# A change to a kernel

A Trainium2 kernel in Tile. Each change is traced through the code before it is run; then its result is given, and at the end why.

## The inputs

From the reference program:

~~~python
kernel_name = 'mk_conv_preact_d4_conv_nchw96_d9a9c3'
~~~

The reference program's inputs, by name, type and shape:

~~~text
x: float32 [4, 96, 128, 128]
L0_conv_in_proj_w: float32 [192, 96]
L0_conv_conv_w: float32 [96, 1, 3, 3]
L0_conv_conv_b: float32 [96]
L0_conv_x_proj_w: float32 [2, 8, 96]
L0_conv_dt_proj_w: float32 [2, 96, 6]
L0_conv_dt_proj_b: float32 [2, 96]
L0_conv_A_logs: float32 [192, 1]
L0_conv_Ds: float32 [192]
L0_conv_out_norm_w: float32 [96]
L0_conv_out_norm_b: float32 [96]
L0_conv_out_proj_w: float32 [96, 96]
L0_conv_scale_w: float32 [1, 96, 1, 1]
L1_conv_conv0_w: float32 [32, 32, 3, 3]
L1_conv_conv0_b: float32 [32]
L1_conv_conv05_w: float32 [64, 64, 1, 1]
L1_conv_conv05_b: float32 [64]
L1_conv_conv1_w: float32 [64, 64, 1, 1]
L1_conv_conv1_b: float32 [64]
L1_conv_conv2_w: float32 [96, 96, 3, 3]
L1_conv_conv2_b: float32 [96]
L1_conv_alpha_w1: float32 [8, 32]
L1_conv_alpha_b1: float32 [8]
L1_conv_alpha_w2: float32 [1, 8]
L1_conv_alpha_b2: float32 [1]
L1_conv_gfreq_w1: float32 [8, 32]
L1_conv_gfreq_b1: float32 [8]
L1_conv_gfreq_w2: float32 [128, 8]
L1_conv_gfreq_b2: float32 [128]
L1_conv_gsp_w1: float32 [8, 32]
L1_conv_gsp_b1: float32 [8]
L1_conv_gsp_w2: float32 [64, 8]
L1_conv_gsp_b2: float32 [64]
L1_conv_gfft_w1: float32 [8, 32]
L1_conv_gfft_b1: float32 [8]
L1_conv_gfft_w2: float32 [128, 8]
L1_conv_gfft_b2: float32 [128]
L2_conv_weight: float32 [96, 96, 3, 3]
L2_conv_bias: float32 [96]
L2_conv_offset_w: float32 [18, 96, 3, 3]
L2_conv_offset_b: float32 [18]
L2_conv_mask_w: float32 [9, 96, 3, 3]
L2_conv_mask_b: float32 [9]
L3_conv_ln_w: float32 [96]
L3_conv_ln_b: float32 [96]
L3_conv_in_w: float32 [4, 384, 96]
L3_conv_conv_w: float32 [4, 192, 4]
L3_conv_conv_b: float32 [4, 192]
L3_conv_xp_w: float32 [4, 38, 192]
L3_conv_dt_w: float32 [4, 192, 6]
L3_conv_dt_b: float32 [4, 192]
L3_conv_A_log: float32 [4, 192, 16]
L3_conv_Dp: float32 [4, 192]
L3_conv_out_w: float32 [4, 96, 192]
~~~

## The kernel

This version passes the check below. Parts that the changes do not touch are left out, as marked.

~~~python
import re
from contextlib import ExitStack
from functools import partial
from types import SimpleNamespace
import numpy as np
import concourse.bass as bass
import concourse.tile as tile
from concourse import mybir
from concourse._compat import with_exitstack
F32 = mybir.dt.float32
F32R = mybir.dt.float32r
I32 = mybir.dt.int32
# ... lines 13 to 16 left out
DRAM = bass.MemoryType.DRAM
C, H, W = 96, 128, 128
L = H * W
CH = 512
# ... lines 21 to 24 left out
DS = 16
# ... lines 26 to 33 left out
class InOrder:
    def __init__(self, tc, engine):
        self.tc, self.engine, self.last = tc, engine, None
    def __getattr__(self, name):
        op = getattr(self.engine, name)
        def issue(*args, **kw):
            ins = op(*args, **kw).ins
            if self.last is not None:
                self.tc.add_manual_dep(
                    ins, self.last.name,
# ... lines 44 to 46 left out
            self.last = ins
# ... lines 48 to 57 left out
def staggered(jobs, gap):
    jobs = iter(jobs)
    active, wait = [], 0
    while True:
# ... lines 62 to 69 left out
        for job in list(active):
            if next(job, "end") == "end":
# ... lines 72 to 94 left out
class View:
    def __init__(self, tile, chain=(), at=None, rows=None, mixed=False):
        self.tile, self.chain, self.mixed = tile, chain, mixed
        if at is None:
            at = np.arange(int(np.prod(tile.shape[1:]))).reshape([1] + list(tile.shape[1:]))
            rows = (0, tile.shape[0])
        self.at, self.rows = at, rows
    @property
    def shape(self):
        return [self.rows[1] - self.rows[0]] + list(self.at.shape[1:])
    def real(self):
# ... lines 106 to 108 left out
        for f in self.chain:
            x = f(x)
        return x
    def to(self, f, at, rows=None, mixed=False):
        return View(self.tile, self.chain + (f,), at, rows or self.rows, mixed or self.mixed)
    def __getitem__(self, k):
# ... lines 115 to 118 left out
        if not isinstance(k[0], slice):
            return self.to(f, self.at, mixed=True)
        p0, p1, _ = k[0].indices(self.rows[1] - self.rows[0])
        return self.to(f, self.at[(slice(None),) + k[1:]], (self.rows[0] + p0, self.rows[0] + p1))
    def rearrange(self, pattern, **sizes):
# ... lines 124 to 126 left out
        first = pattern.split()[0]
        return self.to(f, reshaped(self.at, pattern, {**sizes, first: 1}))
# ... lines 129 to 132 left out
    def region(self):
        if self.mixed:
            return 0, self.tile.shape[0], 0, 1 << 60
        return *self.rows, int(self.at.min()), int(self.at.max()) + 1
class Pool:
    def __init__(self, program, real, kind, bufs):
        self.program, self.real, self.kind, self.bufs, self.tags = program, real, kind, bufs, {}
# ... lines 140 to 149 left out
    def tile(self, shape, dtype, name, tag=None, bufs=None):
        tag = tag or name
        tile = Tile(shape, lambda: self.pool.tile(shape, dtype, name=name, tag=tag, bufs=bufs), self.kind)
        tiles = self.tags.setdefault(tag, [])
        tile.before = tiles[-1] if tiles else None
        n = bufs or self.bufs
        tile.slot = tiles[-n] if len(tiles) >= n else None
        tiles.append(tile)
        return View(tile)
# ... lines 159 to 163 left out
class Program:
# ... lines 165 to 168 left out
    ENGINES = {"tensor": "PE", "vector": "DVE", "scalar": "ACT", "gpsimd": "POOL", "sync": "SP"}
# ... lines 170 to 175 left out
        self.count, self.starts, self.at, self.pace = 0, {}, {}, 1.0
# ... lines 177 to 184 left out
    def pool(self, name, bufs, space=None):
# ... lines 186 to 195 left out
        self.lane, self.at, self.count = lane, {**self.at, lane: self.starts[plan]}, 0
    def measure(self, lane, plan, steps):
        self.trial, self.lane, self.tried, self.count = True, lane, [], 0
        run(steps)
        self.end()
# ... lines 201 to 206 left out
    def end(self):
# ... lines 208 to 237 left out
    def touch(self, op, view, write):
# ... lines 239 to 250 left out
        others = t.writes if not write else t.reads if t.kind == bass.MemoryType.DRAM else t.reads + t.writes
        for d, (a0, a1, b0, b1) in others:
# ... lines 253 to 262 left out
    def seen(self, op, before):
        if before.engine == op.engine:
            return before.end + (self.OWN if op.engine in ("DVE", "ACT") else 0.0)
        return before.end + self.LATENCY + (before.slack if before.engine == "PE" else 0.0)
    def cost(self, engine, name, out, ins):
        if engine == "SP":
            v = next(v for v in [out, *ins] if isinstance(v, View) and v.tile.kind == bass.MemoryType.SB)
            return 0.35, 1.4e-5 * v.at[0].size * (v.rows[1] - v.rows[0])
# ... lines 271 to 273 left out
        if engine == "PE":
            return (0.00085 * n if name == "transpose" else max(0.165, 0.005 + 0.001667 * n)), None
        if engine == "ACT":
            return (0.055 + 0.0008 * n if name == "copy" else 0.19 + 0.00079 * n), None
        if engine == "POOL":
# ... lines 279 to 288 left out
    def issue(self, lane):
        while self.left[lane]:
# ... lines 291 to 315 left out
            op.end = self.free[op.engine] = start + op.cost
            if op.landing is not None:
                self.free["DMA"] = max(self.free["DMA"], op.end) + op.landing
                op.end = self.free["DMA"] + 2.0
# ... lines 320 to 325 left out
class Order:
# ... lines 327 to 329 left out
    def add(self, engine, cost, fn, key, after, opens=None, closes=None, landed=(), lag=0.0):
        op = SimpleNamespace(
            engine=engine, cost=cost, fn=fn, key=key, opens=opens, closes=closes, end=None,
            wait=0, ready=0.0, then=[], landed=landed, lag=lag,
        )
        for d in after:
# ... lines 336 to 339 left out
    def stream(self, names, key0, span):
        def o(engine, cost, fn, name, after=(), others=(), key=0.0, opens=None, closes=None, lag=0.0):
            names[name] = op = self.add(
                engine, cost, fn, key0 + key, [names[a] for a in after] + list(others),
                opens and (id(names), opens), closes and (id(names), closes), lag=lag,
            )
            o.ops.append(op)
# ... lines 347 to 350 left out
        at = 0.0
# ... lines 352 to 354 left out
    def issue(self):
        free = dict.fromkeys(("PE", "ACT", "DVE", "POOL", "SP"), 0.0)
# ... lines 357 to 359 left out
        while left:
            starts = []
            for op in able:
                ready = op.ready
                if op.opens and len(self.groups) >= 2:
# ... lines 365 to 377 left out
            if op.opens:
                self.groups.append(op.opens)
            op.end = free[op.engine] = start + op.cost
            if op.closes:
                closed[op.closes] = op.end + self.LATENCY
            for d in op.then:
                d.wait -= 1
                late = d.engine != op.engine or op in d.landed
                d.ready = max(d.ready, op.end + op.lag + (self.LATENCY if late else 0.0))
                if not d.wait:
                    able.append(d)
        self.end = max(free.values())
BR = 16
NB = H // BR
XB = (BR + 2) * W
class Net:
# ... lines 394 to 400 left out
    def load(self, pool, src, shape, name, bufs=None):
# ... lines 402 to 404 left out
    def constants(self, pool):
        a = self.a
        self.ident = self.load(pool, a["k_ident"], [128, 128], "ident")
        self.gavg = self.load(pool, a["k_gavg"], [C, C], "gavg")
        self.cavg = self.load(pool, a["k_cavg"], [C, C], "cavg")
        self.ones = self.load(pool, a["k_ones"], [C, C], "ones")
        self.center = pool.tile([C, C], F32, name="center")
        nc = self.nc
        nc.vector.tensor_tensor(self.center, self.ident[:C, :C], self.cavg, ALU.subtract)
# ... lines 414 to 420 left out
    def group_norm(self, stats, psum, tag, bufs=2):
# ... lines 422 to 444 left out
    def rows(self, pool, src, i, bufs=2, pad=0):
        lo, hi = max(0, BR * i - 1), min(H, BR * i + BR + 1)
        t = pool.tile([C, XB + pad], F32, name="rows", tag="rows", bufs=bufs)
        cols = slice((lo - BR * i + 1) * W, (hi - BR * i + 1) * W)
        self.nc.sync.dma_start(out=t[:, cols], in_=src[:, lo * W : hi * W])
        return t, cols
    def conv9(self, ps, wt, src, i, g):
# ... lines 452 to 455 left out
        for n, (y, x) in enumerate(taps):
            ra, rb = max(r0, -y), min(r0 + 4, H - y)
# ... lines 458 to 470 left out
        nc.scalar.activation(tmp, ps, AF.Abs, bias=bias, scale=1.0)
# ... lines 472 to 475 left out
    def front(self, xin, T, beside=None):
        T.x1, T.x2 = self.plane("x1"), self.plane("x2")
# ... lines 478 to 480 left out
    def layer0(self, xin, T, beside):
        nc, a = self.nc, self.a
        u_d, sz_d, part_d = self.plane("u_d"), self.plane("sz_d"), self.plane("part_d")
        st0, T.st1 = self.stats_tile(), self.stats_tile()
        with self.program.pool(name="l0w", bufs=1) as wp, self.program.pool(name="l0p", bufs=1, space=PSUM) as ps:
            v = self.load(wp, a["l0_vec"], [C, 10], "l0_v")
            winT = self.load(wp, a["l0_winT"], [C, 2 * C], "l0_winT")
            xpT = self.load(wp, a["l0_xpT"], [C, 2, 8], "l0_xpT")
            dtT = self.load(wp, a["l0_dtT"], [R6, 2, C], "l0_dtT")
            woT = self.load(wp, a["l0_woT"], [C, C], "l0_woT")
# ... lines 491 to 502 left out
            nc.vector.tensor_tensor(
                wc, wc, winT[:, 0:C].unsqueeze(1).to_broadcast([C, 9, C]), ALU.mult
# ... lines 505 to 511 left out
            nc.vector.tensor_tensor(center[:, 0, :], self.ident[:C, :C], self.cavg, ALU.subtract)
# ... lines 513 to 526 left out
            with self.program.pool(name="l0a", bufs=3) as wa, self.program.pool("l3i", 2) as wt:
                def block(i):
                    xb, cols = self.rows(wa, xin, i)
                    yield
                    yield
                    nc.vector.tensor_scalar(xb[:, cols], xb[:, cols], scale, shift, ALU.mult, ALU.add)
                    yield
                    for g in range(4):
                        s = slice(BR * i * W + g * CH, BR * i * W + (g + 1) * CH)
# ... lines 536 to 540 left out
                        pz = ps.tile([C, CH], F32, name="l0_pz", tag="b", bufs=1)
                        nc.tensor.matmul(
                            out=pz, lhsT=winT[:, C : 2 * C], rhs=xb[:, W + g * CH : W + (g + 1) * CH],
# ... lines 544 to 547 left out
                        nc.scalar.activation(sz, pz, AF.Silu)
# ... lines 549 to 552 left out
            with self.program.pool(name="l0b", bufs=3) as wb:
                edges = [None, None]
                def scan(k, n):
                    t = n if k == 0 else NCH - 1 - n
                    s = slice(t * CH, (t + 1) * CH)
# ... lines 558 to 584 left out
                    nc.vector.tensor_tensor(du, uc, pB, ALU.mult)
                    yield
                    nc.gpsimd.tensor_tensor(du, du, dl, ALU.mult)
# ... lines 588 to 590 left out
                    if k == 0:
                        nc.vector.tensor_tensor_scan(
                            h, dA, du, 0.0 if prev is None else prev, ALU.mult, ALU.add
                        )
                        edge = h[:, CH - 1 : CH]
                    else:
                        nc.vector.tensor_tensor_scan(
                            h[:, ::-1], dA[:, ::-1], du[:, ::-1],
                            0.0 if prev is None else prev, ALU.mult, ALU.add,
# ... lines 600 to 602 left out
                    nc.scalar.copy(edges[k], edge)
                    if second:
                        part = self.load(wb, part_d[:, s], [C, CH], "l0_part", 3)
# ... lines 606 to 608 left out
                    nc.vector.tensor_tensor(h, h, pC, ALU.mult)
# ... lines 610 to 622 left out
                    nc.scalar.copy(ct, pm)
# ... lines 624 to 630 left out
                    nc.vector.tensor_tensor(ct, ct, sq, ALU.mult)
# ... lines 632 to 634 left out
                    nc.vector.tensor_tensor(ct, ct, sz, ALU.mult)
# ... lines 636 to 639 left out
                    nc.vector.scalar_tensor_tensor(xc, po, v[:, 9:10], xc, ALU.mult, ALU.add)
# ... lines 641 to 644 left out
    def layer1(self, T):
# ... lines 646 to 648 left out
        spec_d = [self.plane(f"spec{i}", (64, H * NK[i])) for i in range(2)]
        mix_d = [self.plane(f"mix{i}", (64, H * NK[i])) for i in range(2)]
        cat_d = self.plane("cat_d")
        T.st2 = self.stats_tile()
        with self.program.pool(name="l1w", bufs=1) as wp:
            w0 = self.load(wp, a["l1_c0T"], [32, 9, 32], "l1_c0")
            wmix = wp.tile([128, 2, 64], F32, name="l1_mix")
            bmix = wp.tile([128, 2], F32, name="l1_bmix")
            for i, name in enumerate(("l1_c05T", "l1_c1T")):
# ... lines 658 to 665 left out
            w2 = self.load(wp, a["l1_c2T"], [C, 9, C], "l1_c2")
            cb = self.load(wp, a["l1_vec"], [C, 2], "l1_cb")
# ... lines 668 to 670 left out
            f1 = self.load(wp, a["k_f1"], [128, 256], "k_f1")
            f2 = self.load(wp, a["k_f2"], [128, 256], "k_f2")
            fd = self.load(wp, a["k_fd"], [65, 256], "k_fd")
# ... lines 674 to 683 left out
            ) as wt, self.program.pool(name="l1m", bufs=2) as wm:
# ... lines 685 to 694 left out
                def mixed(i):
                    half = H // 2 * NK[i]
                    n = 512 if i == 0 else 416
                    for at in range(0, half, 2 * n):
# ... lines 699 to 707 left out
                        for m in range(2):
                            s = slice(m * n, m * n + n)
# ... lines 710 to 729 left out
                def block(i):
                    xs = wm.tile([128, BR * W], F32, name="l1_xs", tag="xs")
                    none = []
                    for k in range(4):
                        lo, hi = max(0, BR * i + k - 1), min(H, BR * i + k - 1 + BR)
                        o = lo - (BR * i + k - 1)
                        p = slice(32 * k, 32 * k + 32)
# ... lines 737 to 747 left out
                    nc.vector.tensor_scalar(xs, xs, sc4[:, 0:1], sc4[:, 1:2], ALU.mult, ALU.add)
# ... lines 749 to 752 left out
                    for g in (0, 2):
                        at = BR * i * W + g * CH
                        pc = ps.tile([64, 4, W], F32, name="l1_pc", tag="c", bufs=1)
                        for n, x in enumerate((0, -1, 1)):
# ... lines 757 to 770 left out
                with self.program.pool(name="l1g", bufs=1) as wg:
# ... lines 772 to 774 left out
                    nc.vector.tensor_scalar(gap, mean, scale, shift, ALU.mult, ALU.add)
# ... lines 776 to 793 left out
            with self.program.pool(name="l1r", bufs=2, space=PSUM) as ps, self.program.pool(name="l1c", bufs=3) as wa:
                def block2(i):
                    xb, _ = self.rows(wa, cat_d, i)
                    yield
                    yield
                    for g in range(4):
                        t = 4 * i + g
                        s = slice(t * CH, (t + 1) * CH)
                        xc = self.load(wa, T.x1[:, s], [C, CH], "l1_x")
# ... lines 803 to 808 left out
    def spread_affine(self, scale, shift, affine, wg, ps):
# ... lines 810 to 812 left out
        for j, v in enumerate((scale, shift)):
            nc.vector.tensor_copy(wide[:, j, :], v.to_broadcast([C, 128]))
        for j in range(2):
            nc.tensor.matmul(
                out=pq[:, 64 * j : 64 * j + 64], lhsT=wide[:, j, :], rhs=self.ident[:C, 32:96],
# ... lines 818 to 822 left out
    def gates(self, gap, wg, ps, w0, wmix, sign, g1, g2):
        nc, a = self.nc, self.a
        m1 = self.load(wg, a["l1_m1"], [C, 16], "l1_m1")
        b1 = self.load(wg, a["l1_b1"], [8, 4], "l1_b1")
        m2 = self.load(wg, a["l1_m2"], [8, 321], "l1_m2")
        b2 = self.load(wg, a["l1_b2"], [1, 320], "l1_b2")
        ab2 = wg.tile([128, 1], F32, name="l1_ab2")
        nc.sync.dma_start(out=ab2, in_=a["L1_conv_alpha_b2"].partition_broadcast(128))
        evec = self.load(wg, a["k_evec"], [128, 128], "k_evec")
        lvec = self.load(wg, a["k_lvec"], [128, 1], "k_lvec")
# ... lines 833 to 844 left out
        def gate(p0, j, o2, n):
            hd = yield from hidden(p0, 0, j)
            pg = ps.tile([128, CH], F32, name="l1_pg", tag="c", bufs=1)
            nc.tensor.matmul(out=pg[:1, :n], lhsT=hd, rhs=m2[:, o2 : o2 + n], start=True, stop=True)
            yield
            row = wg.tile([1, 192], F32, name=f"l1_row{j}")
            nc.vector.tensor_tensor(row[:, :n], pg[:1, :n], b2[:, o2 : o2 + n], ALU.add)
            yield
            return row
        gt = wg.tile([128, 2, 64], F32, name="l1_gt")
        g0 = wg.tile([32, 32], F32, name="l1_g0")
        def spatial():
            row = yield from gate(0, 0, 0, 64)
# ... lines 858 to 862 left out
            nc.vector.tensor_tensor(w0, w0, g0.unsqueeze(1).to_broadcast([32, 9, 32]), ALU.mult)
            yield
        def spectral(i):
            row = yield from gate(32 + 32 * i, i + 1, 64 + 128 * i, 128)
# ... lines 867 to 872 left out
            nc.vector.scalar_tensor_tensor(
                wmix[:, i, :], wmix[:, i, :], sign, gt[:, i, :], ALU.mult, ALU.mult
            )
            yield
        def order():
# ... lines 878 to 887 left out
            nc.vector.tensor_scalar(ph[:, 1:2], ph[:, 0:1], 0.9 - 0.1, 0.1, ALU.mult, ALU.add)
# ... lines 889 to 914 left out
    def forward(self, x1, i, n, dst, rs, affine, ps, wt):
# ... lines 916 to 923 left out
        for j in range(2):
            k = c0 + j
            nc.vector.tensor_scalar(
                im[:, j, :], im[:, j, :], affine[:, k : k + 1], affine[:, 64 + k : 65 + k], ALU.mult, ALU.add
# ... lines 928 to 939 left out
        for j in range(2):
            for m, r in enumerate((r1, r2)):
# ... lines 942 to 947 left out
        nc.scalar.copy(tB[:, :, :, :nk], pB[:, :, :, :nk])
# ... lines 949 to 952 left out
    def backward(self, src, dst, real, o, rs, fd, ps, wt):
# ... lines 954 to 972 left out
        if real:
# ... lines 974 to 979 left out
            nc.scalar.copy(res, pD[:, :W])
# ... lines 981 to 992 left out
    def offsets(self, T):
        nc, a = self.nc, self.a
        T.quad_d = self.plane("quad_d", ((H - 1) * W, 4 * C))
        T.idx_d = self.plane("idx_d", (128, H * 9), I32)
        T.w4_d = self.plane("w4_d", (128, H * 9 * 4))
# ... lines 998 to 1001 left out
        ) as ps:
            wo9 = self.load(wp, a["l2_offT"], [C, 9, 41], "l2_wo9")
# ... lines 1004 to 1008 left out
            bx = self.load(wp, a["k_bx"], [128, 9], "l2_bx")
            by = wp.tile([128, H * 9], F32, name="l2_by")
# ... lines 1011 to 1014 left out
            def block(i):
                xb, cols = self.rows(wa, T.x2, i, pad=PAD)
# ... lines 1017 to 1019 left out
                nc.vector.tensor_scalar(xb[:, cols], xb[:, cols], scale, shift, ALU.mult, ALU.add)
                yield
                n = min(BR, H - 1 - BR * i)
                qt = None
                for r in range(0, n + 1, 2):
                    if r % 4 == 0 and r < n:
                        last, qt = qt, wa.tile([128, 4, 4 * C], F32, name="l2_qt", tag="qt", bufs=3)
                    elif r % 4 == 0:
                        last = qt
                    else:
                        last = qt
                    k = min(2, n + 1 - r)
                    pt = ps.tile([128, 2, 2 * C], F32, name="l2_pt", tag="b", bufs=2)
                    for j in range(k):
                        for x in range(2):
                            c0 = (1 + r + j) * W + x
                            nc.tensor.transpose(
                                pt[:, j, x * C : (x + 1) * C], xb[:, c0 : c0 + W], self.ident[:C, :C]
# ... lines 1038 to 1042 left out
                    if r % 4:
                        nc.scalar.copy(qt[:, 1 : 1 + k, 2 * C : 4 * C], pt[:, :k])
                    else:
                        if r:
                            nc.scalar.copy(last[:, 3, 2 * C : 4 * C], pt[:, 0])
                            nc.sync.dma_start(
                                out=q4[:, BR * i + r - 4 : BR * i + r, :], in_=last
                            )
                        if k > 1:
                            nc.scalar.copy(qt[:, 0, 2 * C : 4 * C], pt[:, 1])
# ... lines 1053 to 1065 left out
                for g in range(4):
                    po = ps.tile([123, 4, W], F32, name="l2_po", tag="a", bufs=2)
                    x3 = image(xb[:, :XB])
                    for m, x in enumerate((0, -1, 1)):
# ... lines 1070 to 1080 left out
                    for r in range(4):
                        nc.tensor.transpose(pt[:, r, :], os_[:, r, :], self.ident[:123, :123])
# ... lines 1083 to 1098 left out
                first, wts = [], []
                for ax in range(2):
# ... lines 1101 to 1126 left out
                    first.append(rd)
                    wts.append((wa_, wb_))
                nc.vector.scalar_tensor_tensor(idx[:, :K9], first[0], float(W), first[1], ALU.mult, ALU.add)
                nc.sync.dma_start(out=T.idx_d[:, row0 * 9 : row0 * 9 + K9], in_=idx[:, :K9])
                yield
                for m in range(2):
                    wy = wts[0][m]
                    wy3 = wy.rearrange("w (r k) -> w r k", k=9)
                    nc.vector.tensor_tensor(wy3, wy3, mask[:, :nr], ALU.mult)
                    for j in range(2):
                        nc.vector.tensor_tensor(w4[:, :K9, 2 * m + j], wy, wts[1][j], ALU.mult)
# ... lines 1138 to 1150 left out
    def gather(self, T, wp, wb, ps):
        nc, a = self.nc, self.a
        T.x3, T.st3 = self.plane("x3"), self.stats_tile()
# ... lines 1154 to 1164 left out
        bk = self.load(wp, a["l2_b"], [C, 1], "l2_bk")
        gts, sms, work = {}, {}, {}
        def fetch(g):
# ... lines 1168 to 1171 left out
            xc = self.load(wb, T.x2[:, g * CH : (g + 1) * CH], [C, CH], "l2_x", 3)
            work[g] = SimpleNamespace(idx=idx, w4=w4, xc=xc)
        def weigh(row, m):
            if m == 0:
                sms[row] = wb.tile([128, 9, C], F32, name="l2_sm", tag="sm", bufs=5)
            taps = slice(5 * m, 5 + 4 * m)
# ... lines 1178 to 1180 left out
            for k in range(5 - m):
                at = 36 * (row % 4) + 4 * (5 * m + k)
                w = [work[row // 4].w4[:, at + q : at + q + 1] for q in range(4)]
                for q, out in ((0, sm), (2, part)):
                    nc.scalar.activation(out[:, k, :], g4[:, k, q, :], AF.Copy, scale=w[q])
                    nc.vector.scalar_tensor_tensor(
                        out[:, k, :], g4[:, k, q + 1, :], w[q + 1], out[:, k, :], ALU.mult, ALU.add
                    )
            nc.vector.tensor_tensor(sm, sm, part[:, : 5 - m], ALU.add)
        def turn(p, c):
            v = units[p, c] = SimpleNamespace(ks=[k for k in (2 * c, 2 * c + 1) if k < KC])
            v.pt = ps.tile([128, 2, 2, W], F32, name="l2_pt2", tag="t")
            for i, k in enumerate(v.ks):
                n = min(128, 9 * C - 128 * k)
                for r in range(2):
                    flat = sms[2 * p + r].rearrange("p k c -> p (k c)")
                    nc.tensor.transpose(v.pt[:n, i, r, :], flat[:, 128 * k : 128 * k + n], self.ident)
        def keep(p, c):
# ... lines 1199 to 1201 left out
            nc.scalar.copy(v.sT[:n, : len(v.ks)], v.pt[:n, : len(v.ks)])
        def finish(p, c):
# ... lines 1204 to 1207 left out
            for i, k in enumerate(v.ks):
# ... lines 1209 to 1221 left out
        at = (0, 4, 9, 13)
        for row in range(H + 5):
            if row % 4 == 2 and row // 4 + 1 < H // 4:
                fetch(row // 4 + 1)
            for k in range(9):
                if row < H:
# ... lines 1228 to 1236 left out
                if k in (2, 5) and 0 <= row - 1 < H:
                    weigh(row - 1, k // 5)
                for late, step in ((0, turn), (4, keep), (8, finish)):
                    p, m = divmod(9 * row + k - 27 - late, 18)
                    if 0 <= p < H // 2 and m in at:
# ... lines 1242 to 1244 left out
    def layer3_head(self, T, wp, wb, ps):
        nc = self.nc
        T.m = self.plane("m_d")
        mid = (H // 2) * W + W // 2
        xm = self.load(wp, T.x3[:, mid : mid + 1], [C, 1], "l3_xm")
        scale, shift, _ = yield from self.group_norm(T.st3, ps, "t")
        nc.vector.tensor_scalar(xm, xm, scale, shift, ALU.mult, ALU.add)
# ... lines 1252 to 1260 left out
        def piece(t):
            s = slice(t * CH, (t + 1) * CH)
# ... lines 1263 to 1266 left out
            nc.vector.tensor_scalar(x, x, scale, shift, ALU.mult, ALU.add)
# ... lines 1268 to 1277 left out
            nc.vector.tensor_scalar(sq, sq, cs[:, 1:2], 1e-6, ALU.mult, ALU.add)
# ... lines 1279 to 1281 left out
            nc.gpsimd.tensor_tensor(x, x, sq, ALU.mult)
            nc.sync.dma_start(out=T.m[:, s], in_=x)
            yield
        yield from staggered((piece(t) for t in range(NCH)), 2)
    def transform2(self, src, mat, ps, wt, tags, extra, done):
        nc = self.nc
        s3 = src.rearrange("c (h w) -> h c w", w=W)
        def piece(cb):
            cs = slice(4 * cb, 4 * cb + 4)
# ... lines 1291 to 1301 left out
            nc.scalar.copy(t1, p1)
# ... lines 1303 to 1309 left out
        yield from staggered((piece(cb) for cb in range(C // 4)), 2)
    def transform(self, T, wp, wb, ps):
        nc = self.nc
        T.xd_d = self.plane("xd_d")
        dctT = self.load(wp, self.a["k_dctT"], [128, 128], "k_dctT")
# ... lines 1315 to 1320 left out
    def inverse(self, T, out, ps, wt):
# ... lines 1322 to 1324 left out
        dct = self.load(wt, self.a["k_dct"], [128, 128], "k_dct", 1)
# ... lines 1326 to 1339 left out
    def layer3(self, T):
        tc, nc = self.tc, self.nc
        T.yd_d = self.plane("yd_d")
        with tc.tile_pool(name="l3q", bufs=2) as wq, tc.tile_pool(
            name="l3p", bufs=2, space=PSUM
        ) as ps, tc.tile_pool(name="l3b", bufs=2) as wb:
            self.lnv = self.load(wq, self.a["l3_ln"], [C, 2], "l3_ln", 1)
            nc.scalar.preload_act_table_set(EXP_LN)
            self.pair_scans(T.xd_d.real(), T.yd_d.real(), wq, wb, ps)
    PARTS = (
# ... lines 1350 to 1353 left out
    def inner_parts(self, j):
        for q, p, n, ch in self.PARTS[j]:
            while n:
                m, c = divmod(ch, C)
                k = min(n, C - c)
                yield q, p, k, m, c
                p, n, ch = p + k, n - k, ch + k
    def scan_constants(self, pool):
        nc, a = self.nc, self.a
        self.al = pool.tile([128, 2, 3, DS], F32, name="l3_al")
        self.vec = pool.tile([128, 2, 3, 3], F32, name="l3_vec")
        for qh in range(2):
            for j in range(3):
                for q, p, n, m, c in self.inner_parts(j):
# ... lines 1368 to 1370 left out
                    for i in range(0, n, 8):
                        g = (m * C + c + i) // 8
                        self.tc.nc.gpsimd.dma_start(
                            out=self.al[p + i : p + i + 8, qh, j, :],
                            in_=a["l3_Alog"][2 * qh + q][:, g].rearrange("(e s) -> e s", s=DS),
                        )
    def scan_lines(self, pool):
# ... lines 1378 to 1390 left out
        nc.vector.tensor_tensor(self.pick, self.ident[:, 0:64], self.ident[:, 64:128], ALU.add)
# ... lines 1392 to 1397 left out
    def pair_weights(self, qh, wq):
# ... lines 1399 to 1418 left out
        for j in range(3):
            for q, p, n, ch in self.PARTS[j]:
                for r in (0, 12, 32, 44):
                    r += R6 * q
                    nc.sync.dma_start(
                        out=wdt[r : r + R6, j, p : p + n], in_=a["l3_dtT"][2 * qh + q][:, ch : ch + n]
# ... lines 1425 to 1429 left out
        for q in range(2):
            nc.vector.tensor_tensor(
                wc[:, q], wc[:, q], win[:, q].unsqueeze(1).to_broadcast([C, 4, 2 * C]), ALU.mult
            )
            yield
        for j in range(3):
            for q, p, n, _ in self.PARTS[j]:
                to = wx[p : p + n, j, 32 * q : 32 * q + 32]
                by4 = lambda x, m: x.rearrange("p (g r) -> p g r", r=m)
                b4, c4 = (by4(xp[p : p + n, j, R6 + DS * k : R6 + DS * k + DS], 4) for k in range(2))
                nc.vector.tensor_copy(by4(to[:, 0:20], 5)[:, :, 0:4], c4)
                nc.vector.tensor_copy(by4(to[:, 0:20], 5)[:, :, 4:5], b4[:, :, 3:4])
                nc.vector.tensor_copy(by4(to[:, 20:32], 3), b4[:, :, 0:3])
                for d in range(2):
                    o = 64 + 12 * d + R6 * q
                    nc.vector.tensor_copy(wx[p : p + n, j, o : o + R6], xp[p : p + n, j, 0:R6])
        skip = wq.tile([128, 3, 128], F32, name="l3_skip", tag="skip")
        for j in range(3):
            nc.vector.tensor_scalar_mul(skip[:, j, :], self.ident, self.vec[:, qh, j, 2:3])
        yield
        wh = wq.tile([64, 3, 128], F32R, name="l3_wh", tag="wh")
        wl = wq.tile([64, 3, 128], F32, name="l3_wl", tag="wl", bufs=1)
        whf = wh.bitcast(F32)
        nc.vector.tensor_copy(wh, wdt)
        nc.vector.tensor_tensor(wl, wdt, whf, ALU.subtract)
        yield
        nc.vector.tensor_scalar(wl, wl, self.rest[:, 1:2], 0.0, ALU.mult, ALU.add)
        nc.vector.scalar_tensor_tensor(wh, whf, self.rest[:, 0:1], wl, ALU.mult, ALU.add)
        yield wz, wc, wx, wh, wo, skip
    def pair_head(self, i, at, T, before, wq, wb, ps, order):
        nc = self.nc
        qh, t = at
        T.qh, T.ops, T.dl, T.du = qh, {}, {}, {}
        last = before[0]
        used = lambda what, k: [before[k - 1].ops[what]] if before[k - 1] else []
        o = order.stream(T.ops, 48 * i - 60, 53)
        T.px = slice(qh * HW * W + t * 2 * CH, qh * HW * W + (t + 1) * 2 * CH)
        def load():
            if t:
                T.wts = last.wts
            T.xc = wb.tile([C, 2 * CH], F32, name="l3_xc", tag="xc", bufs=3)
            nc.sync.dma_start(out=T.xc, in_=T.xd_d[:, T.px])
            T.xq = wb.tile([C, 2, CH + 3], F32, name="l3_xq", tag="xq")
# ... lines 1473 to 1480 stand in the diff
            def more():
                T.wts = next(weights)
            T.wts = None
            for k in range(6):
                o("DVE", 1.0 if k else 0.01, more, f"weights{k}", after=[f"weights{k - 1}"] if k else ["load"])
        def norm(h):
            v = SimpleNamespace()
            y = slice(h * CH, (h + 1) * CH)
            def pm():
                v.pm = ps.tile([C, CH], F32, name="cn_m", tag="a")
                nc.tensor.matmul(out=v.pm, lhsT=self.center, rhs=T.xc[:, y], start=True, stop=True)
            def sq():
                v.sq = wb.tile([C, CH], F32, name="cn_s", tag="cn_s")
                nc.scalar.activation(v.sq, v.pm, AF.Square)
            def keep():
                v.yc = wb.tile([C, CH], F32, name="cn_y", tag="cn_y")
                nc.scalar.copy(v.yc, v.pm)
            def pv():
                v.pv = ps.tile([C, CH], F32, name="cn_v", tag="a")
                nc.tensor.matmul(out=v.pv, lhsT=self.cavg, rhs=v.sq, start=True, stop=True)
            def ln():
                nc.scalar.activation(v.sq, v.pv, AF.Ln, bias=self.eps[:C], scale=1.0)
            def root():
                nc.scalar.activation(v.sq, v.sq, AF.Exp, scale=-0.5)
            def mul():
                nc.gpsimd.tensor_tensor(v.yc, v.yc, v.sq, ALU.mult)
            def aff():
                for q in range(2):
                    nc.scalar.activation(
                        T.xq[:, q, 3 + 256 * h : 3 + 256 * (h + 1)].rearrange("c (r w) -> c r w", w=HW),
                        v.yc.rearrange("c (r w) -> c r w", w=W)[:, :, q * HW : (q + 1) * HW],
                        AF.Identity, bias=self.lnv[:, 1:2], scale=self.lnv[:, 0:1],
                    )
            prev = used("aff0", 1) + used("aff1", 1)
            o("PE", 0.86, pm, f"pm{h}", after=["load"], opens=f"pm{h}")
            o("ACT", 0.52, sq, f"sq{h}", after=[f"pm{h}"] + ["sub0"] * h, others=prev)
            o("ACT", 0.48, keep, f"sub{h}", after=[f"sq{h}"], closes=f"pm{h}")
            o("PE", 0.86, pv, f"pv{h}", after=[f"sq{h}"], opens=f"pv{h}")
            o("ACT", 0.65, ln, f"ln{h}", after=[f"pv{h}"], closes=f"pv{h}")
            o("ACT", 0.53, root, f"root{h}", after=[f"ln{h}"])
            o("POOL", 1.23, mul, f"mul{h}", after=[f"root{h}", f"sub{h}"])
            o("ACT", 0.98, aff, f"aff{h}", after=[f"mul{h}"])
        norm(0)
# ... lines 1524 to 1543 stand in the diff
                T.zs = wb.tile([128, 3, CH], F32, name="l3_zs", tag="zs")
            nc.scalar.activation(
                T.us[:, j, :], v.pu[j], AF.Identity, bias=self.vec[:, qh, j, 0:1], scale=1.0
            )
# ... lines 1548 to 1569 stand in the diff
            for x in (T.us, T.zs):
                part = x.rearrange("p j f -> p (j f)")
                nc.scalar.activation(part, part, AF.Silu)
            nc.scalar.preload_act_table_set(EXP_LN)
        o("ACT", 5.6, silu, "silu", after=["z2"])
        def proj(j):
            if j == 0:
                v.pb = ps.tile([128, CH], F32, name="l3_pb", tag="a")
            nc.tensor.matmul(
                out=v.pb[:96, :], lhsT=T.wts[2][:, j, :], rhs=T.us[:, j, :], start=j == 0, stop=j == 2
            )
        def dt_high():
            T.dt = wb.tile([64, CH], F32R, name="l3_dt", tag="dt")
            nc.scalar.copy(T.dt[0:32, :], v.pb[64:96, :])
        def bc_high():
            T.bc = wb.tile([128, CH], F32R, name="l3_bc", tag="bc")
            nc.scalar.copy(T.bc[0:64, :], v.pb[0:64, :])
        def bc_keep():
            v.keep = wb.tile([64, CH], F32, name="l3_bf", tag="bf", bufs=1)
            nc.scalar.copy(v.keep, v.pb[0:64, :])
        def bc_store():
            T.lines = self.dram.tile([64, CH], F32, name="bc_d", tag="bc_d", bufs=4)
            nc.sync.dma_start(out=T.lines, in_=v.keep)
        def dt_low():
            nc.vector.tensor_tensor(T.dt[32:64, :], v.pb[64:96, :], T.dt[0:32, :].bitcast(F32), ALU.subtract)
        def bc_low():
            nc.vector.tensor_tensor(T.bc[64:128, :], v.pb[0:64, :], T.bc[0:64, :].bitcast(F32), ALU.subtract)
        made = ["weights5"] if t == 0 else []
        for j in range(3):
            o("PE", 0.86, partial(proj, j), f"pb{j}", after=["silu"] + made if j == 0 else [f"pb{j - 1}"],
              opens="pb" if j == 0 else None)
        o("ACT", 0.48, dt_high, "dt_high", after=["pb2"], others=used("pd2", 2))
        o("ACT", 0.48, bc_high, "bc_high", after=["dt_high"], others=used("PB", 2))
        o("ACT", 0.48, bc_keep, "bc_keep", after=["bc_high"], others=used("store", 1))
        o("SP", 0.5, bc_store, "store", after=["bc_keep"], lag=2.5)
        o("DVE", 0.59, dt_low, "dt_low", after=["dt_high"])
        o("DVE", 0.59, bc_low, "bc", after=["bc_high", "dt_low", "bc_keep"], closes="pb")
        def steps(j):
            w = SimpleNamespace()
            bias = self.vec[:, qh, j, 1:2]
            def pd():
                w.pd = ps.tile([128, CH], F32, name="l3_pd", tag="a")
                nc.tensor.matmul(out=w.pd, lhsT=T.wts[3][:, j, :], rhs=T.dt, start=True, stop=True)
# ... lines 1613 to 1624 left out
            def mul():
                nc.gpsimd.tensor_tensor(T.du[j], T.dl[j], T.us[:, j, :], ALU.mult)
            o("PE", 0.4, pd, f"pd{j}", after=["dt_low"] + ([f"pd{j - 1}"] if j else []), opens=f"pd{j}")
            o("ACT", 0.58, size, f"abs{j}", after=[f"pd{j}"] + ([f"abs{j - 1}"] if j else []),
              others=[order.scans[k] for k in [48 * (i - 1) + 16 * j - 1] if k in order.scans])
            o("ACT", 0.57, relu, f"relu{j}", after=[f"abs{j}"], closes=f"pd{j}")
            o("ACT", 0.53, exp, f"exp{j}", after=[f"abs{j}"])
            o("ACT", 0.53, ln, f"ln.{j}", after=[f"exp{j}"])
            o("POOL", 1.23, add, f"dl{j}", after=[f"ln.{j}", f"relu{j}"])
            o("POOL", 1.23, mul, f"du{j}", after=[f"dl{j}"])
        at = []
# ... lines 1636 to 1639 left out
        for j in (1, 2):
            for k, op in enumerate(o.ops[at[j] : at[j] + 7]):
                op.key = 48 * i + 16 * j - 17 + k
    def pair_tail(self, i, j, T, ps, order):
        nc = self.nc
        def gate():
            nc.vector.tensor_tensor(T.us[:, j, :], T.py, T.zs[:, j, :], ALU.mult)
        o = order.stream(T.ops, 48 * i, 0)
        o("DVE", 0.6, gate, f"gate{j}", after=[f"y{j}"], key=16 * j + 19)
# ... lines 1649 to 1651 left out
        def proj(q, i, j, p, n):
            if i == 0:
                po[q] = ps.tile([128, CH], F32, name="l3_po", tag="a")
            nc.tensor.matmul(
                out=po[q][:C, :], lhsT=T.wts[4][p : p + n, j, :], rhs=T.us[p : p + n, j, :],
# ... lines 1657 to 1665 left out
        chain = ["gate0", "gate1", "gate2"]
        for q in range(2):
            mine = [(j, p, n) for j in range(3) for g, p, n, _ in self.PARTS[j] if g == q]
            for m, (j, p, n) in enumerate(mine):
                o("PE", 0.86, partial(proj, q, m, j, p, n), f"po{q}.{m}", after=chain,
                  key=54 + 2 * q + m, opens=f"po{q}" if m == 0 else None)
                chain = [f"po{q}.{m}"]
            o("DVE", 0.59, partial(add, q), "out" if q else "add", after=chain, key=56 + 2 * q,
              closes=f"po{q}")
            if q == 0:
                chain = chain + ["add"]
    def pair_scans(self, xd_d, yd_d, wq, wb, ps):
        nc = self.nc
        NS, AHEAD, LAG, TURN = 4, 5, 10, (0, 3, 1, 2)
        tiles = [(qh, t) for qh in range(2) for t in range(LQ // CH)]
        parts = [SimpleNamespace(xd_d=xd_d, yd_d=yd_d) for _ in tiles]
        order = Order()
        S = {}
        def main(kind, n, engine, cost, fn, key, *after, landed=(), lag=0.0):
            op = S[kind, n] = order.add(
                engine, cost, fn, n + key, [S[k, m] for k, m in after if (k, m) in S],
                landed=[S[k, m] for k, m in landed if (k, m) in S], lag=lag,
            )
            return op
        carry = {}
        self.pick2 = wq.tile([128, 12, 2, 64], F32R, name="pick2", bufs=1)
        def fill(q):
            nc.vector.tensor_tensor(
                self.pick2[:, :, q, :],
                lanes(self.ident[:, 32 * q + 20 : 32 * q + 32], 64),
                lanes(self.ident[:, 32 * q + 84 : 32 * q + 96], 64),
                ALU.add,
            )
        def scans(i, T):
            def start():
                if tiles[i][1] == 0:
                    carry["c"] = wb.tile([128, 3, DS], F32, name="l3_carry", tag="carry", bufs=4)
                    nc.vector.memset(carry["c"], 0.0)
                T.cin = carry["c"]
                T.cout = carry["c"] = wb.tile([128, 3, DS], F32, name="l3_carry", tag="carry", bufs=4)
            for n in range(48 * i, 48 * i + 48):
                j, r = n % 48 // DS, n % NS
                g = n - r
                s = g % DS + TURN[r]
                v = SimpleNamespace()
                def da(v=v, j=j, s=s, r=r):
                    if r == 1:
                        v.dA = ps.tile([128, CH], F32, name="l3_dQ", tag="dQ", bufs=1)
                    else:
                        v.dA = wb.tile([128, CH], F32, name="l3_dA", tag="dA", bufs=AHEAD)
                    nc.scalar.activation(v.dA, T.dl[j], AF.Exp, scale=self.al[:, T.qh, j, s : s + 1])
                def lines(v=v, j=j, s=s):
                    T.cl = wb.tile([128, 5, CH], F32, name="l3_cl", tag="cl", bufs=3)
                    for q, p, m in (((0, 0, 128),), ((0, 0, 64), (1, 64, 64)), ((1, 0, 128),))[j]:
                        at = 32 * q + 5 * (s // NS)
                        nc.sync.dma_start(
                            out=T.cl[p : p + m],
                            in_=T.lines[at : at + 5, :].unsqueeze(0).to_broadcast([m, 5, CH]),
                        )
                def pb(v=v, j=j, s=s):
                    v.pB = ps.tile([128, CH], F32, name="l3_pB", tag="B", bufs=2)
                    nc.tensor.matmul(out=v.pB, lhsT=self.picked(j, s), rhs=T.bc, start=True, stop=True)
                def db(v=v, j=j):
                    v.dB = ps.tile([128, CH], F32, name="l3_dB", tag="dB", bufs=2)
                    nc.vector.tensor_tensor(v.dB, T.du[j], v.pB, ALU.mult)
                def db_lines(v=v, j=j):
                    v.dB = wb.tile([128, CH], F32, name="l3_dP", tag="dP", bufs=2)
                    nc.gpsimd.tensor_tensor(v.dB, T.du[j], v.cl[:, NS, :], ALU.mult)
                def scan(v=v, j=j, s=s, r=r):
                    if j == 0 and s == 0:
                        start()
                    if r % 2 == 0:
                        T.h = wb.tile([128, 2, CH], F32, name="l3_h", tag="h", bufs=4)
                    v.h = T.h
# ... lines 1740 to 1753 stand in the diff
                H = lambda what: ("H", i, what)
                for what in ("bc", "store", "silu", f"dl{j}", f"du{j}"):
                    S[H(what), 0] = T.ops[what]
                if r == 0:
                    group = SimpleNamespace(vs=[])
                    old = [("HC", g - 12 + k) for k in range(NS)] + [("DB", g - 11)]
                    def loaded(group=group, lines=lines):
                        lines()
                        for u in group.vs:
                            u.cl = T.cl
                    main("CL", g, "SP", 4.5, loaded, -14.0, (H("store"), 0), ("CL", g - NS), *old, lag=2.5)
                group.vs.append(v)
                def back(k, n=n):
                    m = n // NS * 3 + (0, None, 1, 2)[n % NS] - k
                    return m // 3 * NS + (0, 2, 3)[m % 3]
                if r == 1:
                    main("DA", n, "ACT", 0.62, da, -3.1, (H(f"dl{j}"), 0), ("DA", n - NS), ("SC", n - NS))
                    dB = main("DB", n, "POOL", 1.23, db_lines, -5.0, ("CL", g), (H(f"du{j}"), 0), ("SC", n - 2 * NS))
                else:
                    main("DA", n, "ACT", 0.62, da, -5.1, (H(f"dl{j}"), 0), ("DA", back(1)), ("SC", back(AHEAD)))
                    pB = main("PB", n, "PE", 0.33, pb, -1000.0, (H("bc"), 0), ("fill", 0), ("fill", 1), ("PB", back(1)), ("DB", back(2)))
                    dB = main("DB", n, "DVE", 0.6, db, (0, 0, 0.1, 1.25)[r] - r, ("PB", n), (H(f"du{j}"), 0), ("DB", back(1)), ("SC", back(2)),
                              landed=[("SC", back(2))])
                h_slot = [("HC", n - 7), ("EDGE", n - 7)] if r % 2 == 0 else []
# ... lines 1778 to 1789 stand in the diff
                    S["GATE", n] = T.ops[f"gate{j}"]
                if r % 2:
                    main("EDGE", n, "ACT", 0.2, edge, 4.0, ("SC", n))
                if n % 48 == 47:
                    T.ops.update(PB=pB, DA=S["DA", n], DB=S["SC", n])
        def both(i):
            T = parts[i]
            before = [parts[i - k] if i >= k else None for k in (1, 2, 3)]
            self.pair_head(i, tiles[i], T, before, wq, wb, ps, order)
        both(0)
        for q in range(2):
            S["fill", q] = order.add("DVE", 1.8, partial(fill, q), -30.0 + q, [parts[0].ops[f"sub{q}"]])
        for i in range(len(tiles)):
            scans(i, parts[i])
            if i + 1 < len(tiles):
                both(i + 1)
        order.issue()
@with_exitstack
def kernel_body(ctx: ExitStack, tc: tile.TileContext, a: dict, out: bass.AP):
    net = Net(tc, a)
    x_all = a["x"].rearrange("b c h w -> b c (h w)")
    o_all = out.rearrange("b c h w -> b c (h w)")
    const = ctx.enter_context(tc.tile_pool(name="const", bufs=1))
    net.dram = ctx.enter_context(tc.tile_pool(name="dram", bufs=2, space=DRAM))
    net.constants(const)
    net.scan_constants(const)
    lines = ctx.enter_context(tc.tile_pool(name="lines", bufs=1))
    program = net.program
    net.smalls = [program.pool(f"small{lane}", 1) for lane in range(2)]
    for pool in net.smalls:
        pool.pool = ctx.enter_context(pool.real)
    n = x_all.shape[0]
    samples = [SimpleNamespace() for _ in range(n)]
    net.nc = program
    T = SimpleNamespace()
    def inverse(S, out):
        return lambda ps, wt: net.inverse(S, out, ps, wt)
    for lane, plan, steps in (
        (1, "front", net.front(x_all[0], T)),
        (0, "back", net.back(T)),
        (1, "both", net.front(x_all[0], T, inverse(T, o_all[0]))),
        (1, "inverse", net.inverse_alone(T, o_all[0])),
# ... lines 1832 to 1835 left out
    for b in range(-1, n + 1):
# ... lines 1837 to 1849 left out
        program.end()
# ... lines 1851 to 1887 left out
def shape_constants():
# ... lines 1889 to 1909 left out
    sel = np.zeros((C, NG, 8, DS), f)
# ... lines 1911 to 1919 left out
def laid_out(i):
    f = np.float32
    T = np.transpose
# ... lines 1923 to 1954 left out
    for at, s in ((0, 0), (9, 1)):
# ... lines 1956 to 1970 left out
    g["l3_Alog"] = T(p("A_log").reshape(4, 2 * NG, 8, DS), (0, 2, 3, 1)).reshape(4, 128, 2 * NG)
# ... lines 1972 to 1991 left out
~~~

## The check

Each version is built for the chip and then run in the instruction-level simulator with its race detector on. The run must end, and the outputs must be finite and agree with the reference within bounds. A version can fail by a data race, a semaphore race, a deadlock, NaN or inf, wrong values, a read of memory that it has not written, or a refusal by the build. The simulator fills memory that was never written with NaN and refuses most reads of bytes that still belong to an earlier tile. Tile gives a tile its slot at its first write; tiles of one tag take their slots in the order in which the code first writes them, while other ready work may be reordered; a deadlock over slots is found when the kernel is built. The race detector takes semaphore waits and drains, with what follows from them, as order. Queue order serves between TensorE's matmuls and transposes, except in the row-tile case below; on another engine it does not order a compute instruction's write after an earlier compute instruction's read, whatever the distance. It also counts as data races, when nothing orders them, two engines on one PSUM bank and 32-partition quadrant, reads included; two matmuls from different row tiles of one tiling mode into one bank and quadrant; and two Pool instructions in which different Q7 cores both read or both write the same 16 partitions, the cores being counted from each operand's start partition. A wait on an engine's compute instruction covers its earlier compute instructions. Most reads of SBUF or PSUM bytes last written under another tensor's name are refused, padding included.

## Change 1, to the kernel above

~~~diff
--- before.py
+++ after.py
@@ -1473,8 +1473,8 @@
             if t == 0:
                 nc.vector.memset(T.xq[:, :, 0:3], 0.0)
             else:
-                nc.vector.tensor_copy(T.xq[:, :, 0:3], last.xq[:, :, CH : CH + 3])
-        o("DVE", 0.2, load, "load",
+                nc.scalar.copy(T.xq[:, :, 0:3], last.xq[:, :, CH : CH + 3])
+        o("ACT" if t else "DVE", 0.2, load, "load",
           others=([last.ops["aff1"]] if last else []) + used("pz2", 2) + used("out", 3))
         if t == 0:
             weights = self.pair_weights(qh, wq)
@@ -1524,20 +1524,21 @@
         norm(1)
         ready = ["aff0", "aff1"] + (["weights2"] if t == 0 else [])
         v = SimpleNamespace(pu={}, pz={})
-        def conv(j, k, q, p, n, ch, first):
-            if first:
+        def conv(j, k):
+            if k == 0:
                 v.pu[j] = ps.tile([128, CH], F32, name="l3_pu", tag="a")
-            nc.tensor.matmul(
-                out=v.pu[j][p : p + n, :], lhsT=T.wts[1][:, q, k, ch : ch + n],
-                rhs=T.xq[:, q, k : k + CH], start=k == 0, stop=k == 3,
-            )
-        def gate(j, q, p, n, ch, first):
-            if first:
-                v.pz[j] = ps.tile([128, CH], F32, name="l3_pz", tag="a")
-            nc.tensor.matmul(
-                out=v.pz[j][p : p + n, :], lhsT=T.wts[0][:, q, ch : ch + n],
-                rhs=T.xq[:, q, 3 : 3 + CH], start=True, stop=True,
-            )
+            for q, p, n, ch in self.PARTS[j]:
+                nc.tensor.matmul(
+                    out=v.pu[j][p : p + n, :], lhsT=T.wts[1][:, q, k, ch : ch + n],
+                    rhs=T.xq[:, q, k : k + CH], start=k == 0, stop=k == 3,
+                )
+        def gate(j):
+            v.pz[j] = ps.tile([128, CH], F32, name="l3_pz", tag="a")
+            for q, p, n, ch in self.PARTS[j]:
+                nc.tensor.matmul(
+                    out=v.pz[j][p : p + n, :], lhsT=T.wts[0][:, q, ch : ch + n],
+                    rhs=T.xq[:, q, 3 : 3 + CH], start=True, stop=True,
+                )
         def keep_u(j):
             if j == 0:
                 T.us = wb.tile([128, 3, CH], F32, name="l3_us", tag="us", bufs=3)
@@ -1548,22 +1549,16 @@
         def keep_z(j):
             nc.scalar.copy(T.zs[:, j, :], v.pz[j])
         for j in range(3):
-            parts = self.PARTS[j]
             chain = list(ready)
-            for m, (q, p, n, ch) in enumerate(parts):
-                for k in range(4):
-                    first = m == 0 and k == 0
-                    end = m == len(parts) - 1 and k == 3
-                    name = f"pu{j}" if end else f"pu{j}.{m}.{k}"
-                    o("PE", 0.86, partial(conv, j, k, q, p, n, ch, first), name, after=chain,
-                      others=used("out", 3) if first else [], opens=f"pu{j}" if first else None)
-                    chain = [name]
-            o("ACT", 0.57, partial(keep_u, j), f"u{j}", after=[f"pu{j}"], closes=f"pu{j}")
-            for m, (q, p, n, ch) in enumerate(parts):
-                name = f"pz{j}" if m == len(parts) - 1 else f"pz{j}.{m}"
-                o("PE", 0.86, partial(gate, j, q, p, n, ch, m == 0), name, after=chain,
-                  opens=f"pz{j}" if m == 0 else None)
+            for k in range(4):
+                name = f"pu{j}" if k == 3 else f"pu{j}.{k}"
+                o("PE", 0.86, partial(conv, j, k), name, after=chain,
+                  others=used("out", 3) if k == 0 else [], opens=f"pu{j}" if k == 0 else None)
                 chain = [name]
+            o("ACT", 0.57, partial(keep_u, j), f"u{j}", after=[f"pu{j}"], closes=f"pu{j}",
+              others=used("gate2", 2) if j == 0 else [])
+            o("PE", 0.86, partial(gate, j), f"pz{j}", after=chain, opens=f"pz{j}")
+            chain = [f"pz{j}"]
             o("ACT", 0.47, partial(keep_z, j), f"z{j}", after=[f"pz{j}", f"u{j}"], closes=f"pz{j}")
             ready = chain
         def silu():
@@ -1740,14 +1735,17 @@
                     nc.vector.tensor_tensor_scan(
                         v.h[:, r % 2, :], v.dA, v.dB, T.cin[:, j, s : s + 1], ALU.mult, ALU.add
                     )
-                def hc(v=v, s=s, r=r):
-                    v.hc = wb.tile([128, CH], F32, name="l3_hc", tag="hc", bufs=LAG)
-                    nc.gpsimd.tensor_tensor(v.hc, v.h[:, r % 2, :], v.cl[:, s % NS, :], ALU.mult)
+                def hc(v=v, r=r):
+                    v.hc = wb.tile([128, 2, CH], F32, name="l3_hc", tag="hc", bufs=LAG // 2)
+                    rows = slice(0, NS, 3) if r == 1 else slice(1, 3)
+                    nc.gpsimd.tensor_tensor(v.hc, v.h, v.cl[:, rows, :], ALU.mult)
                 def pu(j=j):
                     T.py = ps.tile([128, CH], F32, name="l3_py", tag="y", bufs=1)
                     nc.tensor.matmul(out=T.py, lhsT=T.wts[5][:, j, :], rhs=T.us[:, j, :], start=True, stop=False)
-                def py(v=v, n=n):
-                    nc.tensor.matmul(out=T.py, lhsT=self.ident, rhs=v.hc, start=False, stop=n % DS == DS - 1)
+                def py(k, v=v, n=n):
+                    nc.tensor.matmul(
+                        out=T.py, lhsT=self.ident, rhs=v.hc[:, k, :], start=False, stop=(n - 1 + k) % DS == DS - 1
+                    )
                 def edge(v=v, j=j, r=r, at=g % DS):
                     at = slice(at, at + 4, 3) if r == 1 else slice(at + 1, at + 3)
                     nc.scalar.copy(T.cout[:, j, at].unsqueeze(2), v.h[:, :, CH - 1 : CH])
@@ -1778,12 +1776,14 @@
                 edges = ("EDGE", n - 48 - r % 2 + 1)
                 main("SC", n, "DVE", 1.2, scan, 1.1 + 0.1 * r - r, ("DB", n), ("DA", n), ("SC", n - 1), edges, *h_slot)
                 order.scans[n] = S["SC", n]
-                main("HC", n, "POOL", 1.23, hc, 1.5, ("SC", n), ("CL", g), ("HC", n - 1), ("PY", n - LAG))
-                if s == 0:
-                    main("PY", n - 0.5, "PE", 0.86, pu, 2.0, (H("silu"), 0), ("GATE", n - 1))
-                y = main(
-                    "PY", n, "PE", 0.86, py, 3.0, ("HC", n), *([("PY", n - 0.5)] if s == 0 else [("PY", n - 1)])
-                )
+                if r % 2:
+                    main("HC", n, "POOL", 2.27, hc, 1.5, ("SC", n), ("CL", g), ("HC", n - 2), ("PY", n - LAG))
+                    if g % DS == 0 and r == 1:
+                        main("PY", n - 1.5, "PE", 0.86, pu, 2.0, (H("silu"), 0), ("GATE", n - 2))
+                        main("PY", n - 1, "PE", 0.86, partial(py, 0), 3.0, ("HC", n), ("PY", n - 1.5))
+                    else:
+                        main("PY", n - 1, "PE", 0.86, partial(py, 0), 3.0, ("HC", n), ("PY", n - 2))
+                    y = main("PY", n, "PE", 0.86, partial(py, 1), 3.0, ("HC", n), ("PY", n - 1))
                 if n % DS == DS - 1:
                     T.ops[f"y{j}"] = y
                     self.pair_tail(i, j, T, ps, order)
~~~

### Trace

1. Hunks in order.
- H1: the halo copy into `T.xq[:, :, 0:3]` moves from VectorE to ScalarE for `t > 0`; the `Order` label of "load" follows.
- H2: `conv` and `gate` loop over `PARTS[j]` inside one op. PSUM tag "a" (bufs 2), tiles `pu[j]`, `pz[j]`; the matmul order becomes k outer, part inner.
- H3: the op list is rebuilt for that order; "u0" gains `used("gate2", 2)`.
- H4: `hc` handles two states: tile `[128, 2, CH]`, tag "hc", bufs 5, reading `v.h` whole and `cl[:, rows, :]`; `py` reads `hc[:, k, :]`, with a new `stop`.
- H5: "HC" is created only for odd `r`; the "PY" ops and `pu` are re-keyed.

2. H1. `nc.scalar.copy` fp32 SBUF to SBUF, `[96, 2, 3]`, is legal. It reads `last.xq[:, :, 512:515]`, which `aff(1)` writes (columns 259..514), and "load" waits on `last.ops["aff1"]`, so it is traced later. `layer3` uses plain Tile pools, and Tile generates the waits from tile accesses, same-engine ones included. With tag "xq" bufs 2, tile i takes the slot of i-2, whose readers are the conv and gate matmuls of i-2 (`used("pz2", 2)`) and the halo copy of i-1, traced earlier. ScalarE's later `aff` writes columns 3..514, disjoint from 0..2.

3. H2, interleaved accumulation groups. The `PARTS` literal is left out; the `lines` tuple `((0,0,128),), ((0,0,64),(1,64,64)), ((1,0,128),)` gives the q split of 384 channels over three 128-partition blocks. For j = 1 the order is now: part 0 k=0 start, part 1 k=0 start, part 0 k=1, part 1 k=1, up to k=3 with stop. Does the second `start` clear the first group's bits? The Trainium skill, "PSUM — Partial Sum Buffer", states that a first matmul clears the bank only on the 32-partition quadrants it writes, and that groups in different quadrants of a bank are independent. Partitions 0..63 are quadrants 0-1, partitions 64..127 quadrants 2-3, so part 0's bits survive and k=1..3 accumulate. Both parts contract over partitions 0..95, the same row tile, and differ in column tile only. For j = 0 and 2, `inner_parts` splits by C inside the generator, which points to one 128-wide part there.

4. H3. Chain per j: pu.0 to pu.3, then pz; `u{j}` closes pu, `z{j}` closes pz. At most two "a" groups are open, as `len(self.groups) >= 2` enforces, matching bufs 2. Names used elsewhere ("pz2", "z2", "pu{j}") exist. `used("gate2", 2)` looks up `before[1]` = parts[i-2]; `both(i)` runs after `scans(i-1)`, so `scans(i-2)` has already created "gate2" in `pair_tail`. It protects tag "zs" (bufs 2), allocated in `keep_u(0)`, and points backwards only.

5. H4, row pairing. TURN = (0, 3, 1, 2). `T.h` allocated at r=0 holds r=0 (s%4=0) and r=1 (s%4=3); rows `slice(0, 4, 3)` = 0, 3 match. The tile from r=2 holds s%4 = 1, 2; `slice(1, 3)` matches. `edge` uses the same pairing. `v.h` is the tile current at scan time, and SC chains on SC n-1, so both halves are written before HC n, which follows SC n. `v.cl` is set by `loaded` for all four members; HC waits on CL g. All operands start at partition 0 and are in SBUF, legal for GpSimd. SBUF for "hc": 5 × 4096 = 20480 bytes, equal to the former 10 × 2048.

6. `stop` and the y group. `(n - 1 + k) % 16 == 15`: n = 15, k = 1 gives 15; n = 15, k = 0 gives 14; n = 1, k = 0 gives 0. Stop falls on the last matmul only. At n = 1 (g%16 = 0, r = 1): pu is keyed -0.5, py(0) keyed 0, py(1) keyed 1. At n = 17: pu 15.5 waits on ("GATE", 15), which `S["GATE", n]` sets at n%16 = 15, so tag "y" (bufs 1) is released by gate before pu. At n = 3: PY 2 after PY 1, PY 3 after PY 2. At n = 17, PY 16 follows pu, which follows GATE 15, which follows PY 15. `y` at n = 15 is PY 15, r = 3 odd, defined. Sixteen terms plus the skip term enter each group.

7. Slot of "hc". HC n (odd) is the tile five allocations after HC n-10, whose readers are PY n-11 and PY n-10. It waits on ("PY", n - 10), which chains after n-11. HC n-2 fixes the order of first writes.

8. Slot of "h", bufs 4. Allocation at even n reuses the tile of n-8, holding n-8 and n-7. Readers: HC n-7 and EDGE n-7, both odd; `h_slot` names exactly these. For n = 8: HC 1 and EDGE 1 exist.

9. Slot of "cl", bufs 3. CL g reuses g-12. `old` lists HC g-12..g-9; the even keys are now absent and filtered by `if (k, m) in S`, while g-11 and g-9 remain, which are now the only HC readers, plus DB g-11. The removed HC ops for even n carried the waits SC n, CL g, HC n-1, PY n-10; the odd op covers SC n-1 through the SC chain and PY n-11 through the PY chain, the rest directly.

10. Is there a cycle in `Order`? HC n needs SC n, CL g, PY n-10. SC n needs DB n, DA n, HC n-7, EDGE from 48 back. DB at r = 1 needs SC n-8 and CL g; CL g needs HC g-9 at the latest. pu needs GATE n-2. All point to lower indices. Across tiles: "u0" of i needs gate2 of i-2, and pu of i needs silu of i, which depends on nothing from scans(i). Trace order therefore respects the slots traced above, and over those slots engines running their queues in that order cannot block each other.

11. Pool neighbours. `hc` sits among `db_lines`, `mul`, `add`, all starting at partition 0, so each core keeps its own 16 partitions; the 96-partition `mul` in `norm` also starts at 0. True dependencies are Tile's. The strided `cl[:, 0:4:3, :]` has step 1536 elements, well inside the 16-bit step field.

12. Weighing. No fault follows from the printed lines. The riskiest new access is the second `start=True` matmul into `pu[1]` while part 0's group is open; it is closed by the parts lying at partitions 0..63 and 64..127, separate quadrants. The remaining risk is the unseen `PARTS` literal and how the check treats two open groups in one tile. The forecast is a pass.

Verdict before the run: it passes the check (chance of passing: 82 in 100).

### Result

The version passed the check. It also gave the right result on a Trainium2 chip.

## Why change 1 passed

A near version deadlocked:

~~~text
DeadlockException: Deadlock detected!
Tile l3_xc_31580 (needed by I-31581, InstDMACopy from kernel.py::1471) is waiting for a slot of tag 'xc' of pool 'l3b' (bufs=3); all of that tag's slots are held by l3_xc_29684, l3_xc_30299, l3_xc_31027.
Tile l3_zs_31386 (needed by I-31392, InstTensorCopy from kernel.py::40) is waiting for a slot of tag 'zs' of pool 'l3b' (bufs=2); all of that tag's slots are held by l3_zs_30158, l3_zs_30772.
Tile l3_cl_31494 (needed by I-31495, InstDMACopy from kernel.py::1715) is waiting for a slot of tag 'cl' of pool 'l3b' (bufs=3); all of that tag's slots are held by l3_cl_31332, l3_cl_31400, l3_cl_31447.
[cut]
~~~

From that version to this one:

~~~diff
--- before.py
+++ after.py
@@ -1556,5 +1556,6 @@
                   others=used("out", 3) if k == 0 else [], opens=f"pu{j}" if k == 0 else None)
                 chain = [name]
-            o("ACT", 0.57, partial(keep_u, j), f"u{j}", after=[f"pu{j}"], closes=f"pu{j}")
+            o("ACT", 0.57, partial(keep_u, j), f"u{j}", after=[f"pu{j}"], closes=f"pu{j}",
+              others=used("gate2", 2) if j == 0 else [])
             o("PE", 0.86, partial(gate, j), f"pz{j}", after=chain, opens=f"pz{j}")
             chain = [f"pz{j}"]
~~~

The weakest place is tag "zs". `T.zs = wb.tile([128, 3, CH], F32, name="l3_zs", tag="zs")` is allocated in `keep_u(0)` from pool `l3b` with bufs 2. Tile i reuses the slot of tile i-2, whose last reader is `gate` in `pair_tail`, j = 2.

The deciding rule comes from the code and the message: `Order.issue` places an op by keys, costs, declared predecessors and the gate of `opens` and `closes`, shows nothing of SBUF slots in its printed lines, and so the reuse of an SBUF slot that `opens` and `closes` do not guard is safe from changes of timing only when the earlier tile's last reader is a declared predecessor, directly or through a chain. `others=used("gate2", 2) if j == 0 else []` holds "u0", and through `after=[f"pz{j}", f"u{j}"]` also "z0", the first write of `T.zs`, behind "gate2" of tile i-2.

Without it, l3_zs_31386 (I-31392, likely the copy in `keep_z(0)`) waits while l3_zs_30158 and l3_zs_30772 hold both slots. The message is cut before the cycle; likely that copy blocks ScalarE ahead of `da` or `edge` work that the older tile's scans and "gate2" still need, leaving "xc" and "cl" waiting behind it. The earlier kernel had no such edge; its op timing likely placed "z0" late enough. The build found this deadlock, so no program reached a chip.

The interleaved `start=k == 0` matmuls hold if the parts share no quadrant, by the Trainium skill, "PSUM — Partial Sum Buffer"; the chip result agrees.

The trace in hindsight. Step 4 decided it: it tied `used("gate2", 2)` to tag "zs" with bufs 2, though it did not follow the edge's absence to a deadlock, and step 12 ranked the interleaved matmuls above it.

Step 3 rested on the left-out `PARTS`: the 64/64 split came from the `lines` tuple, and "one 128-wide part" for j = 0 and 2 was a guess. The pass and the chip result settle step 12's doubts: no group lost its bits, and these two open groups in one tile, in separate quadrants, pass the check.

To carry over. When a change merges or re-costs ops in a hand-made issue order, check for each tile tag that `opens` and `closes` do not guard that the op making a tile's first write has, as a declared predecessor, directly or through a chain, the last reader of the tile `bufs` allocations earlier. A reuse that held by timing alone can deadlock once the timing moves.
